# A change to a kernel

A Trainium2 kernel in Tile for eight cores. Each change is traced through the code before it is run; then its result is given, and at the end why.

## The inputs

From the reference program:

~~~python
kernel_name = 'mk_macaron_d1_jaxref_r8_8a8c38'
~~~

The reference program's inputs, by name, type and shape, before any split over the cores:

~~~text
L0_attn_hidden_states: bfloat16 [1, 1024, 512]
L0_attn_w_qkv: bfloat16 [1536, 512]
L0_attn_q_ln_w: bfloat16 [512]
L0_attn_q_ln_b: bfloat16 [512]
L0_attn_k_ln_w: bfloat16 [512]
L0_attn_k_ln_b: bfloat16 [512]
L0_attn_w_out: bfloat16 [512, 512]
L0_ffn_W_gate: bfloat16 [1376, 512]
L0_ffn_W_up: bfloat16 [1376, 512]
L0_ffn_W_down: bfloat16 [512, 1376]
~~~

## The kernel

This version passes the check below.

~~~python
import numpy as np
import ml_dtypes
from concourse import mybir
import concourse.bass as bass
from concourse.libnrt import PhysicalAddress, get_dma_mask_from_physical, logical_to_physical_core_id
from concourse.kernels.custom_comms.mesh import tile_mesh_alltoall_device
G = [list(range(8))]
MESH = ("core_a", "core_b", "hbm")
BF = mybir.dt.bfloat16
F32 = mybir.dt.float32
AF = mybir.ActivationFunctionType
AX = mybir.AxisListType
OP = mybir.AluOpType
EPS = 1e-5
NEG = -1.0e30
NT = 11
ACT_EVAC = 1
CUTS = (slice(0, 256), slice(256, 512))
TILES = (3, 2, 7, 1, 6, 5, 4)
LAST = TILES[-1]
FSTART = [0, 128, 256, 384, 512, 608, 736, 864, 992, 1120, 1248]
WD = ((0, 640), (608, 1120), (1120, 1376))
def input_shard_spec():
    return {
        "L0_attn_hidden_states": (None, MESH, None),
        "L0_attn_q_ln_w": (MESH,),
        "L0_attn_q_ln_b": (MESH,),
        "L0_attn_k_ln_w": (MESH,),
        "L0_attn_k_ln_b": (MESH,),
    }
def _consts():
    bf = ml_dtypes.bfloat16
    pos = np.arange(1024)
    krows = np.stack([pos // 128 * 128, pos // 128 * 128, pos % 128, pos % 128]).astype(np.float32)
    slopes = np.zeros((8, 4, 4), np.float32)
    for core in range(8):
        for h in range(4):
            sl = np.float32(2.0 ** (-(core * 4 + h + 1) / 4.0))
            hi = np.float32(bf(sl))
            slopes[core, :, h] = [hi, np.float32(bf(sl - hi))] * 2
    return krows.astype(bf), slopes
def units_of(i):
    if i == TILES[0]:
        return [(0,), (1,), (2,), (3,)]
    if i == LAST and i != 1:
        return [(0, 1), (2,), (3,)] if i < 4 else [(0,), (1,), (2,), (3,)]
    return [(0, 1), (2, 3)] if i < 4 else [(0,), (1,), (2,), (3,)]
def groups_of(i):
    if i == LAST:
        return [((0, 1), "pe"), ((2,), "pe"), ((3,), "pe")]
    return [((0, 1), "dma"), ((2, 3), "dma")]
def attention_order(tiles=TILES):
    S1 = [("s1", (t, u)) for t in tiles for u in range(len(units_of(t)))]
    order, late = [], []
    pe = dve = act = dma = 0.0
    slots, bfree = [0.0] * 3, [0.0] * 2
    prep_done = (5.0, 0.6, 4.0, 2.6)
    left = {g: sum(len(groups_of(t)) for t in tiles if t // 2 == g) for g in range(4)}
    opened = set()
    SEM = 0.12
    while S1 or late:
        cand = []
        if S1:
            t, u = S1[0][1]
            cand.append((max(pe, slots[0] if t != TILES[0] or u < 2 else 0.0, prep_done[t // 2]), 0, S1[0]))
        if late:
            r, nm, ar = late[0]
            if nm == "ptr":
                r = max(r, slots[0])
            elif ar[0] // 2 not in opened:
                r = max(r, bfree[0])
            cand.append((max(pe, r), 1, (nm, ar)))
        st, _, (nm, ar) = min(cand)
        order.append((nm, ar))
        t, u = ar
        n = 128 * (t + 1)
        w = n + 128 if t == 1 else n
        if nm == "s1":
            S1.pop(0)
            heads = units_of(t)[u]
            pe = st + (len(heads) * (w + 128)) / 1400.0 + 0.05
            in_b = t == TILES[0] and u >= 2
            if not in_b:
                slots.pop(0)
            dve = max(dve, pe + SEM) + 0.065 + len(heads) * w * 0.00104
            act = max(act, dve + SEM) + len(heads) * (0.16 + w * 0.000833)
            if not in_b:
                slots.append(act + SEM)
                slots.sort()
            for g, (hs, how) in enumerate(groups_of(t)):
                if hs[-1] == heads[-1]:
                    if how == "pe":
                        late.append((act + SEM - 0.3, "ptr", (t, g)))
                    else:
                        dma = max(dma + 0.35, act + 1.5) + len(hs) * w * 0.000875
                        late.append((dma + 1.2 + (0.35 if t == 6 else 0.0), "pv", (t, g)))
        elif nm == "ptr":
            late.pop(0)
            cols = len(groups_of(t)[u][0]) * w
            pe = st + cols * 0.00052
            pool = slots
            pool.pop(0)
            if u == ACT_EVAC:
                act = done = max(act, pe + SEM) + 0.16 + cols * 0.000833
            else:
                dve = done = max(dve, pe + SEM) + 0.065 + cols * 0.00052
            pool.append(done + SEM)
            pool.sort()
            late.append((done + SEM, "pv", ar))
        else:
            late.pop(0)
            pe = st + 0.03 * len(groups_of(t)[u][0]) * (w // 128)
            if t // 2 not in opened:
                opened.add(t // 2)
                bfree.pop(0)
            left[t // 2] -= 1
            if left[t // 2] == 0:
                order.append(("fin", (t // 2,)))
                dve = max(dve, pe + SEM) + 0.45
                bfree.append(dve + SEM)
                bfree.sort()
        late.sort()
    return order
def kernel(tc, ins, outs):
    nc = tc.nc
    x_in = ins["L0_attn_hidden_states"]
    wg, wu, wd = ins["L0_ffn_W_gate"], ins["L0_ffn_W_up"], ins["L0_ffn_W_down"]
    wqkv, wo = ins["L0_attn_w_qkv"], ins["L0_attn_w_out"]
    lnv = [ins["L0_attn_q_ln_w"], ins["L0_attn_q_ln_b"], ins["L0_attn_k_ln_w"], ins["L0_attn_k_ln_b"]]
    out = outs[0]
    krows_np, slopes_np = _consts()
    krows_d = nc.inline_tensor(krows_np, name="krows_table")
    slopes_d = nc.inline_tensor(slopes_np, name="slopes_table")
    pid = nc.gpsimd.partition_id()
    with tc.sbuf_pool(name="w", bufs=1) as wp, tc.sbuf_pool(name="t", bufs=2) as tp, \
            tc.psum_pool(name="ps", bufs=1) as pp, \
            tc.manual_schedule(engines={mybir.EngineType.PE, mybir.EngineType.Activation, mybir.EngineType.DVE}):
        def psA(name):
            return pp.tile([128, 2, 512], F32, name=name, tag="A", bufs=3)
        def psB(name, dt=F32, n=512):
            return pp.tile([128, n], dt, name=name, tag="B", bufs=2)
        x = wp.tile([128, 512], BF, name="x")
        nc.sync.dma_start(out=x[:], in_=x_in[0])
        nc.scalar.preload_act_table(AF.Sqrt)
        wz = wp.tile([128, 512], BF, name="wz")
        nc.vector.memset(wz[:], 0.0)
        ident_t = wp.tile([128, 128], BF, name="ident_t")
        mask_t = wp.tile([128, 128], BF, name="mask_t")
        ident, mask_qk = ident_t[:], mask_t[:]
        fw = ((0, 1376),)
        wgT = [wp.tile([128, 4, n], BF, name=f"wgT{i}") for i, (_, n) in enumerate(fw)]
        wuT = [wp.tile([128, 4, n], BF, name=f"wuT{i}") for i, (_, n) in enumerate(fw)]
        wdT = [wp.tile([128, n, 512], BF, name=f"wdT{i}") for i, n in enumerate((5, 4, 2))]
        wqT = [wp.tile([128, 4, 512], BF, name=f"wqT{i}") for i in range(3)]
        woT = wp.tile([128, 4, 512], BF, name="woT")
        wraw = wp.tile([128, NT, 512], BF, name="wraw")
        WG = ((0, 4, 0), (4, 4, 512), (8, 3, 1024))
        for f0, nf in ((0, 4), (4, 4), (8, 2)):
            nc.sync.dma_start(out=wraw[:, f0:f0 + nf, :],
                              in_=wg[128 * f0:128 * (f0 + nf), :].rearrange("(a p) d -> p a d", p=128))
        nc.sync.dma_start(out=wraw[0:96, 10, :], in_=wg[1280:1376, :])
        wb4 = wp.tile([4, 64], BF, name="wb4")
        for i in range(4):
            nc.sync.dma_start(out=wb4[i:i + 1, :], in_=lnv[i][:].unsqueeze(0))
        eps = wp.tile([128, 1], F32, name="eps")
        nc.gpsimd.memset(eps[:], EPS)
        eps4 = wp.tile([128, 1], F32, name="eps4")
        nc.gpsimd.memset(eps4[:], 64.0 * 4.0 * EPS)
        identf = wp.tile([128, 128], F32, name="identf")
        ident2 = wp.tile([128, 128], BF, name="ident2")
        ones = wp.tile([128, 128], F32, name="ones")
        mean_w = wp.tile([128, 1], BF, name="mean_w")
        nc.gpsimd.memset(mean_w[:], 1.0 / 512.0)
        zero = wp.tile([128, 128], F32, name="zero")
        nc.gpsimd.memset(zero[:], 0.0)
        for dst, fill, op in ((ident_t, 1.0, OP.not_equal), (ident2, 2.0, OP.not_equal), (mask_t, NEG, OP.is_ge),
                              (identf, 1.0, OP.not_equal)):
            nc.gpsimd.affine_select(out=dst[:], in_=zero[:], pattern=[[-1, 128]], compare_op=op, fill=fill, base=0,
                                    channel_multiplier=1)
        transposed_weights = [t[:] for t in (wuT[0], *wdT, *wqT)]
        with tc.collective(replica_groups=G, shared_outs=transposed_weights, sems=0, alternate_barrier_sems=True) as cc:
            cc.wait_entry_barrier(synchronizes=transposed_weights)
        nc.sync.dma_start_transpose(out=wuT[0][:], in_=wu[:, :])
        for i, (lo, hi) in enumerate(WD):
            nc.sync.dma_start_transpose(out=wdT[i][:], in_=wd[:, lo:hi])
        for i in range(3):
            nc.sync.dma_start_transpose(out=wqT[i][:], in_=wqkv[512 * i:512 * i + 512, :])
        wor = wp.tile([128, 4, 512], BF, name="wor")
        tc.keep_in_program_order(nc.sync.dma_start(out=wor[:], in_=wo[:, :].rearrange("(k p) d -> p k d", p=128)))
        fin = [wp.tile([128, 8, cs.stop - cs.start], BF, name=f"fin{c}") for c, cs in enumerate(CUTS)]
        vaug = wp.tile([128, 8, 4, 17], BF, name="vaug")
        nc.gpsimd.memset(vaug[:], 0.125)
        nc.gpsimd.memset(ones[:], 1.0)
        qz = wp.tile([128, 4, 8, 128], BF, name="qz")
        def warm(n):
            ps = psB("warm")
            for _ in range(n):
                nc.tensor.matmul(ps[:], lhsT=wz[:, 0:128], rhs=wz[:], start=True, stop=True)
        def wt_mm(g, c):
            f0, nf, lo = WG[g]
            ps = pp.tile([128, 2, 2, 512], BF, name=f"wt{g}{c}", tag="A", bufs=3)
            for d in range(2):
                for f in range(nf):
                    w = min(128, 1376 - lo - 128 * f)
                    nc.tensor.transpose(ps[:, 0, d, 128 * f:128 * f + w],
                                        wraw[0:w, f0 + f, 256 * c + 128 * d:256 * c + 128 * d + 128], ident[0:w, 0:w])
            return ps
        def wt_evac(ps, g, c):
            _, nf, lo = WG[g]
            n = min(128 * nf, 1376 - lo)
            dst, src = wgT[0][:, 2 * c:2 * c + 2, lo:lo + n], ps[:, 0, :, 0:n]
            if c == 0:
                nc.vector.tensor_copy(dst, src)
            else:
                nc.scalar.copy(dst, src)
        def stat_tiles(tag, parts):
            return (tp.tile([128, parts, 6], F32, name=f"st_{tag}", tag="st"),
                    tp.tile([128, 2], F32, name=f"mv_{tag}", tag=f"mv_{tag}"),
                    tp.tile([128, 1], F32, name=f"sd_{tag}", tag="sd"),
                    tp.tile([128, 1], F32, name=f"rs_{tag}", tag=f"rs_{tag}"))
        def rstd(t, e):
            st, mv, sd, rs = t
            nc.vector.bn_aggr(mv[:], st[:])
            nc.scalar.activation(sd[:], mv[:, 1:2], AF.Sqrt, bias=e[:])
            nc.vector.reciprocal(rs[:], sd[:])
            return mv, rs
        def normalize(dst, src, mv, rs):
            nc.vector.tensor_scalar(out=dst, in0=src, scalar1=mv[:, 0:1], scalar2=rs[:],
                                    op0=OP.subtract, op1=OP.mult)
        def transposed(src, tag, make=None, neg=()):
            dst = tp.tile([128, 4, 128], BF, name=f"xT_{tag}", tag="xT")
            for c in range(2):
                if make is not None:
                    make(c)
                ps = psB(f"tr_{tag}{c}", BF, 1024)
                for d in (2 * c, 2 * c + 1):
                    nc.tensor.transpose(ps[:, 128 * (d % 2):128 * (d % 2) + 128], src[:, 128 * d:128 * d + 128], ident)
                o = dst[:, 2 * c:2 * c + 2, :].rearrange("p a b -> p (a b)")
                if c in neg:
                    nc.vector.tensor_scalar(out=o, in0=ps[:, 0:256], scalar1=-1.0, scalar2=None, op0=OP.mult)
                else:
                    nc.vector.tensor_copy(o, ps[:, 0:256])
            return dst
        def ln_t(src, t, tag, e):
            xn = tp.tile([128, 512], BF, name=f"xn_{tag}", tag="xn")
            st, mv, sd, rs = t
            nc.vector.bn_aggr(mv[:], st[:])
            nc.scalar.activation(sd[:], mv[:, 1:2], AF.Sqrt, bias=e[:])
            xc = [tp.tile([128, 256], F32, name=f"xc{c}_{tag}", tag=f"xc{c}") for c in range(2)]
            nc.vector.tensor_scalar(out=xc[0][:], in0=src[0], scalar1=mv[:, 0:1], scalar2=None, op0=OP.subtract)
            nc.scalar.activation(xc[1][:], src[1], AF.Identity, scale=-1.0, bias=mv[:, 0:1])
            nc.vector.reciprocal(rs[:], sd[:])
            nc.vector.tensor_scalar(out=xn[:, 0:256], in0=xc[0][:], scalar1=rs[:], scalar2=None, op0=OP.mult)
            nc.scalar.activation(xn[:, 256:512], xc[1][:], AF.Copy, scale=rs[:])
            def make(c):
                pass
            return transposed(xn, tag, make, (1,))
        def gate_up(xT, tag, between=None, scale=None):
            hT = wp.tile([128, NT, 128], BF, name=f"hT_{tag}", tag="hT")
            groups = ((0, 4), (4, 4), (8, 3)) if tag == "a" else ((0, 4), (4, 4), (8, 2), (10, 1))
            ps = [None] * len(groups)
            def mm(g, wi, xT=xT, fs=None, ds=range(4)):
                f0, nf = groups[g]
                for fi in range(nf) if fs is None else fs:
                    w = (wgT, wuT)[wi][0]
                    c0 = FSTART[f0 + fi]
                    for d in ds:
                        nc.tensor.matmul(ps[g][:, wi, 128 * fi:128 * fi + 128], lhsT=w[:, d, c0:c0 + 128],
                                         rhs=xT[:, d, :], start=(d == 0), stop=(d == 3))
            def act(g):
                f0, nf = groups[g]
                n = 128 * nf
                hv = hT[:, f0:f0 + nf, :]
                if scale is not None:
                    rb = scale[:].unsqueeze(1).to_broadcast([128, nf, 128])
                    sc = [tp.tile([128, 4, 128], F32, name=f"sc{k}_{g}", tag=f"sc{k}") for k in range(2)]
                    sg = tp.tile([128, 4, 128], BF, name=f"sg_{tag}{g}", tag="sg")
                    for k in range(2):
                        nc.vector.tensor_tensor(out=sc[k][:, 0:nf, :], in0=ps[g][:, k, 0:n].rearrange("p (a b) -> p a b", b=128),
                                                in1=rb, op=OP.mult)
                    nc.scalar.activation(sg[:, 0:nf, :], sc[0][:, 0:nf, :], AF.Silu)
                    nc.vector.tensor_tensor(out=hv, in0=sg[:, 0:nf, :], in1=sc[1][:, 0:nf, :], op=OP.mult)
                    return
                sg = tp.tile([128, 512], BF, name=f"sg_{tag}{g}", tag="sg")
                nc.scalar.activation(sg[:, 0:n], ps[g][:, 0, 0:n], AF.Silu)
                nc.vector.tensor_tensor(out=hT[:, f0:f0 + nf, :].rearrange("p a b -> p (a b)"), in0=sg[:, 0:n],
                                        in1=ps[g][:, 1, 0:n], op=OP.mult)
            for g in range(len(groups)):
                ps[g] = psA(f"gu_{tag}{g}")
            if tag == "a":
                mm(0, 0), mm(1, 0), mm(2, 0)
                warm(2)
                for g in range(3):
                    mm(g, 1), act(g)
            else:
                for ds in ((0, 1), (2, 3)):
                    for wi in range(2):
                        mm(0, wi, xT, (0,), ds)
                mm(0, 0, xT, (1,))
                between[0]()
                mm(0, 0, xT, (2,))
                xN = between[1]()
                mm(0, 0, xT, (3,)), mm(0, 1, xT, (1, 2, 3)), act(0)
                scale = None
                for g in range(1, len(groups)):
                    mm(g, 0, xN), mm(g, 1, xN), act(g)
            return hT
        def down_mm(y, hT, cs, f, **kw):
            k = 96 if f == 4 else 128
            i, j = (0, f) if f < 5 else (1, f - 5) if f < 9 else (2, f - 9)
            nc.tensor.matmul(y[:, 0:cs.stop - cs.start], lhsT=hT[0:k, f, :], rhs=wdT[i][0:k, j, cs], **kw)
        def down(hT, ys, fs):
            for c, y in enumerate(ys):
                if fs[0] == 0:
                    nc.tensor.matmul(y[:, 0:256], lhsT=ident2[:], rhs=x[:, 256 * c:256 * c + 256], start=True, stop=False)
                for f in fs:
                    down_mm(y, hT, slice(256 * c, 256 * c + 256), f, start=False, stop=(f == 10))
        def residual(dst, y, resid, c, st=None):
            nc.vector.scalar_tensor_tensor(out=dst[:, 256 * c:256 * c + 256], in0=y[:, 0:256], scalar=0.5,
                                           in1=resid[:, 256 * c:256 * c + 256], op0=OP.mult, op1=OP.add)
            if st is not None:
                nc.vector.bn_stats(st[:, c, :], dst[:, 256 * c:256 * c + 256])
        kT = wp.tile([128, 1024], BF, name="kT")
        nc.gpsimd.memset(kT[64:128, :], 0.0)
        nc.gpsimd.dma_start(out=kT[64:68, :], in_=krows_d[:, :])
        slopes = wp.tile([128, 4], F32, name="slopes")
        nc.gpsimd.dma_start(out=slopes[64:68, :], in_=slopes_d[bass.ds(pid, 1)].rearrange("o p h -> (o p) h"))
        nc.gpsimd.tensor_scalar(out=wb4[0:2, :], in0=wb4[0:2, :], scalar1=0.25, scalar2=None, op0=OP.mult)
        hm = wp.tile([64, 4], F32, name="hm")
        nc.gpsimd.memset(hm[:], 1.0)
        for base, cm, step in ((0, 1, -16), (15, -1, 16)):
            nc.gpsimd.affine_select(out=hm[:], in_=hm[:], pattern=[[step, 4]], compare_op=OP.is_ge, fill=0.0, base=base,
                                    channel_multiplier=cm)
        x1 = wp.tile([128, 512], F32, name="x1")
        ta = stat_tiles("a", 1)
        nc.vector.bn_stats(ta[0][:, 0, :], x[:])
        warm(8)
        w0 = [wt_mm(0, 0), wt_mm(0, 1)]
        xTa = ln_t([x[:, 0:256], x[:, 256:512]], ta, "a", eps)
        for g, c in ((0, 0), (0, 1), (1, 0), (1, 1), (2, 0), (2, 1)):
            wt_evac(w0[c] if g == 0 else wt_mm(g, c), g, c)
        nc.scalar.preload_act_table(AF.Silu)
        nc.vector.memset(qz[:], 0.0)
        for h in range(4):
            rows = qz[64:68, h, :, :].rearrange("p a b -> p (a b)")
            nc.vector.tensor_scalar(out=rows, in0=rows, scalar1=slopes[64:68, h:h + 1], scalar2=None, op0=OP.add)
        hT = gate_up(xTa, "a")
        wbp = psB("wbp", BF, 1024)
        nc.tensor.transpose(wbp[0:64, 0:4], wb4[:], ident[0:4, 0:4])
        wbc = wp.tile([64, 4], F32, name="wbc")
        nc.scalar.copy(wbc[:], wbp[0:64, 0:4])
        nc.scalar.preload_act_table(AF.Sqrt)
        ys = [psA(f"y_a{c}")[:, 0, :] for c in range(2)]
        for fs in ((0, 1, 2, 3, 4), (5, 6, 7, 8), (9, 10)):
            down(hT, ys, fs)
        tb = stat_tiles("b", 2)
        for c in range(2):
            nc.vector.bn_stats(tb[0][:, c, :], ys[c][:, 0:256])
        warm(5)
        mvb = tb[1]
        nc.vector.bn_aggr(mvb[:], tb[0][:])
        xcb = tp.tile([128, 512], BF, name="xcb", tag="xn")
        nc.vector.tensor_scalar(out=xcb[:, 0:256], in0=ys[0][:, 0:256], scalar1=mvb[:, 0:1], scalar2=None, op0=OP.subtract)
        nc.scalar.activation(xcb[:, 256:512], ys[1][:, 0:256], AF.Identity, scale=-1.0, bias=mvb[:, 0:1])
        c8, n8, r8, epsq = [wp.tile([128, 1], F32, name=nm) for nm in ("c8", "n8", "r8", "epsq")]
        nc.scalar.activation(c8[:], mvb[:, 1:2], AF.Sqrt, scale=64.0, bias=eps4[:])
        m1, nm1 = wp.tile([128, 1], F32, name="m1"), wp.tile([128, 1], F32, name="nm1")
        nc.vector.tensor_scalar(out=nm1[:], in0=mvb[:, 0:1], scalar1=-0.5, scalar2=None, op0=OP.mult)
        nc.vector.tensor_scalar(out=epsq[:], in0=mvb[:, 1:2], scalar1=4.0 * EPS, scalar2=EPS, op0=OP.add, op1=OP.mult)
        nc.vector.tensor_scalar(out=n8[:], in0=c8[:], scalar1=-1.0, scalar2=None, op0=OP.mult)
        xT2 = transposed(xcb, "b", neg=(1,))
        nc.vector.reciprocal(r8[:], c8[:])
        nc.vector.tensor_scalar(out=m1[:], in0=mvb[:, 0:1], scalar1=0.5, scalar2=None, op0=OP.mult)
        wqh = wp.tile([64, 2, 4], F32, name="wqh")
        for a in range(2):
            nc.vector.tensor_scalar(out=wqh[:, a, :], in0=hm[:], scalar1=wbc[:, a:a + 1], scalar2=2.0 * a - 1.0, op0=OP.mult,
                                    op1=OP.mult)
        for c in range(2):
            nc.scalar.activation(x1[:, 256 * c:256 * c + 256], ys[c][:, 0:256], AF.Identity, scale=0.5, bias=nm1[:])
        send = wp.tile([128, 8, 64], BF, name="send")
        sendk = wp.tile([128, 8, 64], BF, name="sendk")
        sendv = wp.tile([128, 8, 64], BF, name="sendv")
        recv = wp.tile([128, 8, 64], BF, name="recv")
        recvk = wp.tile([128, 8, 64], BF, name="recvk")
        recvv = wp.tile([128, 8, 64], BF, name="recvv")
        cls, stt, psq = [], [], []
        for i in range(3):
            if i == 0:
                psq.append([psA("qkv0")[:, 0, :], psB("qkv0b")])
            else:
                psq.append([psA(f"qkv{i}")[:, 0, :]])
            for lo, n in ((0, 256), (256, 256)) if i == 0 else ((0, 512),):
                for d in range(4):
                    nc.tensor.matmul(psq[i][lo // 256][:, 0:n], lhsT=xT2[:, d, :], rhs=wqT[i][:, d, lo:lo + n],
                                     start=(d == 0), stop=(d == 3))
        warm(2)
        womp = psB("wom_ps")
        for d in range(4):
            for k in range(4):
                nc.tensor.matmul(womp[:, d:d + 1], lhsT=wor[:, k, 128 * d:128 * d + 128], rhs=mean_w[:], start=(k == 0),
                                 stop=(k == 3))
        for i in range(2):
            cls.append(tp.tile([128, 512], (F32, BF)[i], name=f"cl{i}", tag=f"cl{i}", bufs=1))
            stt.append(stat_tiles(f"qk{i}", 1))
        def clip(i):
            for lo, n in ((0, 256), (256, 256)) if i == 0 else ((0, 512),):
                nc.vector.tensor_scalar(out=cls[i][:, lo:lo + n], in0=psq[i][lo // 256][:, 0:n], scalar1=c8[:], scalar2=n8[:],
                                        op0=OP.min, op1=OP.max)
        def stats(i):
            nc.vector.bn_stats(stt[i][0][:, 0, :], cls[i][:])
        def aggr(i):
            nc.vector.bn_aggr(stt[i][1][:], stt[i][0][:])
            nc.scalar.activation(stt[i][2][:], stt[i][1][:, 1:2], AF.Sqrt, bias=epsq[:])
        def split(t):
            return t[:].rearrange("p (s c) -> p s c", c=64)
        vs = wp.tile([128, 512], BF, name="vs")
        cq = wp.tile([128, 512], F32, name="cq")
        clip(0), stats(0), aggr(0)
        nc.scalar.activation(cq[:], cls[0][:], AF.Identity, scale=-1.0, bias=stt[0][1][:, 0:1])
        clip(1)
        nc.vector.reciprocal(stt[0][3][:], stt[0][2][:])
        nc.scalar.activation(send[:], split(cq), AF.Copy, scale=stt[0][3][:])
        stats(1), aggr(1)
        nc.vector.reciprocal(stt[1][3][:], stt[1][2][:])
        nc.vector.tensor_scalar(out=sendk[:], in0=split(cls[1]), scalar1=stt[1][1][:, 0:1], scalar2=stt[1][3][:],
                                op0=OP.subtract, op1=OP.mult)
        wom, womb = wp.tile([128, 4], F32, name="wom"), wp.tile([128, 4], BF, name="womb")
        nc.scalar.activation(vs[:], psq[2][0][:, 0:512], AF.Copy, scale=r8[:])
        nc.vector.tensor_copy(wom[:], womp[:, 0:4])
        nc.vector.tensor_copy(womb[:], wom[:])
        nc.vector.tensor_scalar(out=sendv[:].rearrange("p s c -> p (s c)"), in0=vs[:], scalar1=1.0, scalar2=-1.0, op0=OP.min,
                                op1=OP.max)
        nc.scalar.preload_act_table(AF.Exp)
        xfer = [(recv, send), (recvk, sendk), (recvv, sendv)]
        with tc.collective(replica_groups=G, shared_outs=[dst[:] for dst, _ in xfer], sems=3) as cc:
            incs = [cc.remote_dma_broadcast_einops(dst[:], src[:], remote_sem=sem, rearrange="R p S f -> S p R f")
                    for sem, (dst, src) in zip(cc.sems, xfer)]
            for sem, inc, (dst, _) in zip(cc.sems, incs, xfer):
                cc.wait_inc(sem, inc, acquire=[dst[:]])
        woR = wp.tile([128, 4, 512], BF, name="woR")
        nc.sync.dma_start_transpose(out=woR[:], in_=wo[:, :])
        qt = wp.tile([64, 8, 128], BF, name="qt")
        psg, psks = [], []
        for g in range(2):
            ps = psB(f"psq{g}", BF, 1024)
            psg.append(ps)
            for r in range(4):
                nc.tensor.transpose(ps[0:64, 128 * r:128 * r + 128], recv[:, 4 * g + r, :], ident)
            for r0, nr in ((0, 2), (2, 2)) if g == 0 else ((0, 4),):
                ps = pp.tile([128, 2048], BF, name=f"psk{g}{r0}", tag="A", bufs=3)
                psks.append(ps)
                for r in range(nr):
                    nc.tensor.transpose(ps[0:64, 128 * r:128 * r + 128], recvk[:, 4 * g + r0 + r, :], ident)
        nc.scalar.activation(kT[0:64, 0:256], psks[0][0:64, 0:256], AF.Identity, scale=wbc[:, 2:3], bias=wbc[:, 3:4])
        nc.scalar.activation(kT[0:64, 512:1024], psks[2][0:64, 0:512], AF.Identity, scale=wbc[:, 2:3], bias=wbc[:, 3:4])
        def flat(t):
            return t.rearrange("p a b -> p (a b)")
        def expand(eng, r2, src, heads=range(4)):
            for h in heads:
                ins = eng.tensor_scalar(out=flat(qz[0:64, h, 2 * r2:2 * r2 + 2, :]), in0=src, scalar1=wqh[:, 0, h:h + 1],
                                        scalar2=wqh[:, 1, h:h + 1], op0=OP.mult, op1=OP.add)
                if eng is nc.gpsimd:
                    tc.keep_in_program_order(ins)
        nc.scalar.copy(flat(qt[:, 4:8, :]), psg[1][0:64, 0:512])
        expand(nc.vector, 1, psg[0][0:64, 256:512], (0, 1))
        nc.vector.tensor_scalar(out=kT[0:64, 256:512], in0=psks[1][0:64, 0:256], scalar1=wbc[:, 2:3], scalar2=wbc[:, 3:4],
                                op0=OP.mult, op1=OP.add)
        nc.vector.tensor_copy(flat(qt[:, 0:4, :]), psg[0][0:64, 0:512])
        nc.gpsimd.tensor_copy(vaug[:, :, :, 0:16], recvv[:].rearrange("p r (h d) -> p r h d", h=4))
        expand(nc.gpsimd, 1, flat(qt[:, 2:4, :]), (2, 3))
        expand(nc.gpsimd, 3, flat(qt[:, 6:8, :]))
        expand(nc.gpsimd, 2, flat(qt[:, 4:6, :]))
        expand(nc.gpsimd, 0, flat(qt[:, 0:2, :]))
        for d in range(4):
            nc.gpsimd.tensor_scalar(out=woT[:, d, :], in0=woR[:, d, :], scalar1=wom[:, d:d + 1], scalar2=None, op0=OP.subtract)
        att = wp.tile([128, 8, 64], BF, name="att")
        negm, os_, probs, pts = {}, {}, {}, {}
        def s1(i, u):
            heads = units_of(i)[u]
            in_b = i == TILES[0] and u >= 2
            ps = psB(f"s1_{i}_{u}") if in_b else psA(f"s1_{i}_{u}")
            subs = [(1, ps[:, 0, :].rearrange("p (h c) -> p h c", h=2)), (0, ps[:, 1, 0:256].rearrange("p (h c) -> p h c", h=2))] \
                if i == 1 else [(i, ps[:] if len(heads) == 2 else ps[:].unsqueeze(1) if in_b else ps[:].rearrange("p a b -> p (a b)").unsqueeze(1))]
            for t, sc in subs:
                n = 128 * (t + 1)
                for hh, h in enumerate(heads):
                    for k0 in range(0, n, 512):
                        k1 = min(n, k0 + 512)
                        nc.tensor.matmul(sc[:, hh, k0:k1], lhsT=qz[:, h, t, :], rhs=kT[:, k0:k1], start=True, stop=k1 < n)
                    nc.tensor.matmul(sc[:, hh, n - 128:n], lhsT=ident, rhs=mask_qk, start=False, stop=True)
            gi = [g for g, (hs, _) in enumerate(groups_of(i)) if heads[-1] in hs][0]
            ghs, how = groups_of(i)[gi]
            if heads[0] == ghs[0]:
                probs[(i, gi)] = tp.tile([128, 2048], BF, name=f"p{i}_{gi}", tag="p", bufs=4)
                pts[(i, gi)] = tp.tile([128, 2048], BF, name=f"pt{i}_{gi}", tag="pt", bufs=6)
            last = i == LAST and gi == len(groups_of(i)) - 1
            if last:
                p_end, pt_end = wp.tile([128, 256], BF, name="p_end"), wp.tile([128, 256], BF, name="pt_end")
                probs["end"], pts["end"] = p_end, pt_end
            p = probs[(i, gi)]
            for t, sc in subs:
                nm = tp.tile([128, 2], F32, name=f"negm{t}_{u}", tag="negm", bufs=5)
                for hh, h in enumerate(heads):
                    negm[t, h] = nm[:, hh:hh + 1]
                nc.vector.tensor_reduce(nm[:, 0:len(heads)], sc[:, :, 0:128 * (t + 1)], axis=AX.X, op=OP.max, negate=True)
            for t, sc in subs:
                n = 128 * (t + 1)
                for hh, h in enumerate(heads):
                    o = ghs.index(h) * n + (512 if (i, t) == (1, 0) else 0)
                    m = n - 256 if last else n
                    nc.scalar.activation(p[:, o:o + m], sc[:, hh, 0:m], AF.Exp, bias=negm[t, h])
                    if last:
                        nc.scalar.activation(p_end[:], sc[:, hh, m:n], AF.Exp, bias=negm[t, h])
            if how == "dma" and heads[-1] == ghs[-1]:
                m = 768 if i == 1 else len(ghs) * 128 * (i + 1)
                nc.sync.dma_start_transpose(out=pts[(i, gi)][:, 0:m].rearrange("p (b q) -> p b q", q=128), in_=p[:, 0:m])
        def keep_warm(g):
            for _ in range(2):
                nc.tensor.matmul(os_[g][:, 256:512], lhsT=ident, rhs=kT[:, 0:256], start=True, stop=True)
        def ptr(i, gi):
            m = len(groups_of(i)[gi][0]) * 128 * (i + 1)
            parts = [((i, gi), m - 256), ("end", 256)] if gi == len(groups_of(i)) - 1 else [((i, gi), m)]
            for key, m in parts:
                if len(parts) == 2 and key != "end":
                    ps = psB(f"pt{i}_{gi}_ps{m}", BF, 1024)
                else:
                    ps = pp.tile([128, 2048], BF, name=f"pt{i}_{gi}_ps{m}", tag="A", bufs=3)
                for b in range(m // 128):
                    nc.tensor.transpose(ps[:, 128 * b:128 * b + 128], probs[key][:, 128 * b:128 * b + 128], ident)
                if gi == ACT_EVAC:
                    nc.scalar.copy(pts[key][:, 0:m], ps[:, 0:m])
                else:
                    nc.vector.tensor_copy(pts[key][:, 0:m], ps[:, 0:m])
            if gi == 0 and LAST // 2 in os_:
                for _ in range(4):
                    nc.tensor.matmul(os_[LAST // 2][:, 256:512], lhsT=ident, rhs=kT[:, 0:256], start=True, stop=True)
        def pv(i, gi):
            if i // 2 not in os_:
                os_[i // 2] = psB(f"o{i // 2}")
            pt = pts[(i, gi)]
            b = 0
            for t in (1, 0) if i == 1 else (i,):
                for h in groups_of(i)[gi][0]:
                    c = 68 * (t % 2) + 17 * h
                    for j in range(t + 1):
                        if i == LAST and gi == len(groups_of(i)) - 1 and j == t - 1:
                            pt, b = pts["end"], 0
                        nc.tensor.matmul(os_[i // 2][:, c:c + 17], lhsT=pt[:, 128 * b:128 * b + 128],
                                         rhs=vaug[:, j, h, :], start=(j == 0), stop=(j == t))
                        b += 1
        pending = []
        def flush():
            while pending:
                pending.pop(0)()
        def fin_o(g):
            ov = os_[g][:, 0:136].rearrange("p (t a) -> p t a", t=8)
            ri = tp.tile([128, 8], F32, name=f"ri{g}", tag="ri")
            nc.vector.reciprocal(ri[:], ov[:, :, 16])
            pending.append(lambda: nc.vector.tensor_tensor(
                out=att[:, 2 * g:2 * g + 2, :].rearrange("p t (h d) -> p (t h) d", h=4), in0=ov[:, :, 0:16],
                in1=ri[:].unsqueeze(2).to_broadcast([128, 8, 16]), op=OP.mult))
        for name, args in attention_order():
            {"s1": s1, "ptr": ptr, "pv": pv, "fin": fin_o}[name](*args)
            if name == "pv" and args in ((3, 0), (2, 0), (6, 0)):
                keep_warm(args[0] // 2)
            if name in ("s1", "ptr"):
                flush()
        flush()
        nc.scalar.preload_act_table(AF.Sqrt)
        yos = [psA(f"yo{c}")[:, 0, :] for c in range(2)]
        for c in range(2):
            nc.tensor.matmul(yos[c][:, 0:256], lhsT=identf[:], rhs=x1[:, 256 * c:256 * c + 256], start=True, stop=False)
        arec = wp.tile([128, 8, 64], BF, name="arec")
        tile_mesh_alltoall_device(tc, arec[:], att[:], "R p S f -> S p R f", replica_groups=G)
        aT = transposed(arec[:].rearrange("p r f -> p (r f)"), "o")
        x2 = wp.tile([128, 512], F32, name="x2")
        tcs = stat_tiles("c", 2)
        _, mvc, sdc, rsc = tcs
        xcc = tp.tile([128, 512], BF, name="xcc", tag="xn")
        xTc = tp.tile([128, 4, 128], BF, name="xT_c", tag="xT")
        for c in range(2):
            cs = slice(256 * c, 256 * c + 256)
            for d in range(4):
                nc.tensor.matmul(yos[c][:, 0:256], lhsT=aT[:, d, :], rhs=woT[:, d, cs], start=False, stop=(d == 3))
            (nc.vector.tensor_copy if c == 0 else nc.scalar.copy)(xcc[:, cs], yos[c][:, 0:256])
            if c == 0:
                nc.vector.bn_stats(tcs[0][:, c, :], yos[c][:, 0:256])
        m2 = wp.tile([128, 1], F32, name="m2")
        for c in range(2):
            ps = psB(f"tr_c{c}", BF, 1024)
            for d in (2 * c, 2 * c + 1):
                nc.tensor.transpose(ps[:, 128 * (d % 2):128 * (d % 2) + 128], xcc[:, 128 * d:128 * d + 128], ident)
            nc.vector.tensor_copy(xTc[:, 2 * c:2 * c + 2, :].rearrange("p a b -> p (a b)"), ps[:, 0:256])
            if c == 0:
                nc.vector.bn_stats(tcs[0][:, 1, :], yos[1][:, 0:256])
        nc.vector.bn_aggr(mvc[:], tcs[0][:])
        nc.scalar.activation(sdc[:], mvc[:, 1:2], AF.Sqrt, bias=eps[:])
        nc.scalar.preload_act_table(AF.Silu)
        nc.vector.reciprocal(rsc[:], sdc[:])
        diag = wp.tile([128, 128], F32, name="diag")
        nc.vector.tensor_scalar(out=diag[:], in0=identf[:], scalar1=rsc[:], scalar2=None, op0=OP.mult)
        rsb = wp.tile([128, 128], F32, name="rsb")
        def row_mean():
            for d in range(4):
                nc.tensor.matmul(yos[0][:, 256:257], lhsT=aT[:, d, :], rhs=womb[:, d:d + 1], start=(d == 0), stop=(d == 3))
            nc.vector.tensor_tensor(out=m2[:], in0=m1[:], in1=yos[0][:, 256:257], op=OP.add)
            for c in range(2):
                nc.scalar.activation(x2[:, 256 * c:256 * c + 256], yos[c][:, 0:256], AF.Identity, bias=m2[:])
        def spread():
            ps = psB("rsb_ps")
            nc.tensor.matmul(ps[:, 0:128], lhsT=ones[:], rhs=diag[:], start=True, stop=True)
            xN = tp.tile([128, 4, 128], BF, name="xN", tag="xT")
            for h in (slice(0, 2), slice(2, 4)):
                nc.vector.tensor_tensor(out=xN[:, h, :], in0=xTc[:, h, :], in1=ps[:, 0:128].unsqueeze(1).to_broadcast([128, 2, 128]),
                                        op=OP.mult)
            nc.scalar.copy(rsb[:], ps[:, 0:128])
            return xN
        hT = gate_up(xTc, "c", (row_mean, spread), rsb)
        x3 = [wp.tile([128, cs.stop - cs.start], BF, name=f"x3_{c}") for c, cs in enumerate(CUTS)]
        y = [psB("y_c0"), psB("y_c1")]
        for c, fs in ((0, range(11)), (1, range(11))):
            cs = CUTS[c]
            for f in fs:
                down_mm(y[c], hT, cs, f, start=(f == 0), stop=(f == 10))
            if fs[-1] == 10:
                nc.vector.scalar_tensor_tensor(out=x3[c][:], in0=y[c][:, 0:cs.stop - cs.start], scalar=0.5, in1=x2[:, cs],
                                               op0=OP.mult, op1=OP.add)
        with tc.collective(replica_groups=G, shared_outs=[f_[:] for f_ in fin], sems=len(CUTS)) as cc:
            for arm in tc.SwitchCoreId([mybir.EngineType.Pool, mybir.EngineType.SP], n=512):
                node, rank = arm.node_id_4, arm.logical % 8
                first = arm.logical - rank
                phys = [logical_to_physical_core_id(first + r, node) for r in range(8)]
                pa = PhysicalAddress.from_phys(phys[0], node_id=node)
                masks = [get_dma_mask_from_physical(p, phys[0]) for p in phys]
                for c in range(len(CUTS)):
                    cc.remote_dma(fin[c][:, rank, :], x3[c][:], remote_sem=cc.sems[c], pid=pa.pnc, routing_id=pa.rid,
                                  dma_engine_mask=masks[rank])
                for c, cs in enumerate(CUTS) if rank == 0 else ():
                    cc.wait_inc(cc.sems[c], sum(bin(m).count("1") for m in masks), acquire=[fin[c][:]])
                    nc.sync.dma_start(out=out[0].rearrange("(r p) d -> p r d", p=128)[:, :, cs],
                                      in_=fin[c][:])
~~~

## The check

Each version is built for the chip and then run in the instruction-level simulator with its race detector on. The run must end, and the outputs must be finite and agree with the reference within bounds. A version can fail by a data race, a semaphore race, a deadlock, NaN or inf, wrong values, a read of memory that it has not written, or a refusal by the build. The simulator fills memory that was never written with NaN and refuses most reads of bytes that still belong to an earlier tile. Tile gives a tile its slot at its first write; tiles of one tag take their slots in the order in which the code first writes them, while other ready work may be reordered; a deadlock over slots is found when the kernel is built.

## Change 1, to the kernel above

~~~diff
--- before.py
+++ after.py
@@ -16,7 +16,7 @@
 NT = 11
 ACT_EVAC = 1
 CUTS = (slice(0, 256), slice(256, 512))
-TILES = (3, 2, 7, 1, 6, 5, 4)
+TILES = (3, 1, 2, 7, 6, 5, 4)
 LAST = TILES[-1]
 FSTART = [0, 128, 256, 384, 512, 608, 736, 864, 992, 1120, 1248]
 WD = ((0, 640), (608, 1120), (1120, 1376))
~~~

### Trace

1. The diff has one hunk. `TILES` goes from `(3, 2, 7, 1, 6, 5, 4)` to `(3, 1, 2, 7, 6, 5, 4)`. It alters the `S1` order in `attention_order`, and so the emitted order of s1, ptr, pv and fin. Touched are PSUM tags A (3 slots) and B (2 slots), SBUF tags `p` (4), `pt` (6) and `negm` (5), and the reads of `qz`, `kT` and `vaug`. `TILES[0]` stays 3 and `LAST` stays 4, so `units_of` and `groups_of` return the same values.

2. Does tile 1 read its `qz` pair too early? Tile 1 reads `qz[:, h, 1, :]` and `qz[:, h, 0, :]`, pair 0, written by `expand(nc.gpsimd, 0, flat(qt[:, 0:2, :]))`, the last expand on Pool. Those writes are emitted before any s1, so Tile orders the read. The expand needs only `qt` and `wqh`, produced earlier on DVE and ACT; Pool waits for nothing in the attention loop. PE merely stalls, which `prep_done` models as 5.0.

3. The order function run by hand (PE time). Tile 3: four s1 from 0.6, PE ends at 2.63, and the pvs become ready at 6.73 and 7.97. s1(1,0) starts at 5.0, s1(1,1) at 5.78, s1(2,0) at 6.56. Then pv(3,0) at 7.34 opens group 1, s1(2,1) runs at 7.97, pv(3,1) at 8.75, s1(7,0..2) from 8.99 to 11.80. pv(1,0) at 11.80 opens group 0 and leaves `bfree` empty.

4. Can `bfree[0]` be read on the empty list? The next late entries are pv(1,1) at 12.24, then pv(2,0) at 13.26 and pv(2,1) at 14.28; their groups are open. pv(1,1) brings `left[0]` to 0 (tile 0 is not in `TILES`, so it began at 2) and appends one entry. pv(7,0) is ready only at 17.86, after fin(1). No IndexError arises.

5. B slots in the middle. `s1_3_2` and `s1_3_3` hold both first; `os_[1]` and `os_[0]` follow them and need only ACT's exps, already earlier in the order. No third B tile is written while groups 1 and 0 are both open: fin(0) precedes s1(7,3), fin(1) follows pv(2,1) and precedes s1(6,1).

6. `fin_o` leaves its multiply in `pending`. Could PE wait for a slot whose last reader comes behind a DVE instruction that waits for PE? After fin(0) comes s1(7,3), after fin(1) s1(6,1), and each ends in `flush()`. The next B writer, pv(7,0) at 17.89, is emitted later than both multiplies.

7. The tail is the sharper place, because `ptr(4, 2)` takes a B tile through `if len(parts) == 2 and key != "end"`, beside `os_[2]`. That needs `os_[3]` finished first. Continuing: pv(7,1) at 21.22, pv(6,0) at 23.04, s1(4,1) at 23.46, s1(4,2) at 24.42. Then s1(4,3) could start at 25.11 while pv(6,1) can at 25.03, so pv(6,1) goes first and fin(3) is emitted. s1(4,3) follows at 25.45, just ahead of ptr(4,0) at 25.50, and flushes the multiply. ptr(4,2) comes only after s1(4,3); at most `os_[2]` is then live. Closed.

8. `pt` slots: the first six tiles are (3,0),(3,1),(1,0),(1,1),(2,0),(2,1). (7,0) needs pv(3,0) and (7,1) needs pv(3,1), both emitted before s1(7,0). (6,0) and (6,1) need pv(1,*), emitted before s1(6,0). (5,0) and (5,1) need pv(2,*), emitted before s1(5,0). Before tile 4, `p` is released by DMA transposes that wait on those and on the exps that write it. No cycle.

9. `negm`: a tile 1 unit writes two tiles, then ACT reads them; five slots cover one unit, and the older readers are earlier in ACT's order.

10. Does `keep_warm` destroy sums? It starts a group in columns 256:512 of an `os_` bank. The Trainium skill's PSUM page says `first_mm` clears bits over the whole bank, not data. It is emitted after a complete `pv`, each of whose groups ended with `stop`, and later ones open with `start`. After pv(2,0) group 1 is still unfinished, so the tile is live.

11. Results: `fin_o(0)` runs after pv(1,0) and pv(1,1) fill 136 columns; `fin_o(1)` after tiles 3 and 2. `att` rows are the same set, and arithmetic within each tile is unchanged.

12. No fault is found. The riskiest new point is the B slot at ptr(4,2), closed by pv(6,1) and its fin preceding s1(4,3). The forecast is a pass, with a longer PE stall before tile 1.

Verdict before the run: it passes the check (chance of passing: 88 in 100).

### Result

The version passed the check.

## Why change 1 passed

A near version deadlocked:

~~~text
concourse.bass_interp.DeadlockException: Deadlock detected!
Tile pt4_2_ps384_988 (needed by I-989, InstMatmult from kernel.py::529) is waiting for a slot of tag 'B' of pool 'ps' (bufs=2); all of that tag's slots are held by o0_981, o2_912.
If the tiles on a line above must be live at the same time, raise bufs= for their tag or give some of them another tag.
Core 0, ins I-990, InstMatmult from kernel.py::529 deadlocked waiting for instruction I-989, InstMatmult from kernel.py::529 to start in instruction I-990
Core 0, ins I-991, InstMatmult from kernel.py::529 deadlocked waiting for instruction I-990, InstMatmult from kernel.py::529 to start in instruction I-991
[cut]
~~~

From that version to this one:

~~~diff
--- before.py
+++ after.py
@@ -17,5 +17,5 @@
 ACT_EVAC = 1
 CUTS = (slice(0, 256), slice(256, 512))
-TILES = (3, 2, 7, 6, 5, 1, 4)
+TILES = (3, 1, 2, 7, 6, 5, 4)
 LAST = TILES[-1]
 FSTART = [0, 128, 256, 384, 512, 608, 736, 864, 992, 1120, 1248]
~~~

The easiest break is the B-tagged tile in `ptr(4, 2)`: `if len(parts) == 2 and key != "end"` takes `psB`, where `bufs=2`. By the code, `attention_order` does not model this: `if nm == "ptr": r = max(r, slots[0])` consults the A slots, not `bfree`.

The near version's message shows the break. `pt4_2_ps384` waits for tag B while `o0` and `o2` hold both slots. `o2` cannot finish first, since `pv(4, 2)` needs this transpose. With tile 1 sixth in `TILES`, group 0 is opened late; replayed through `attention_order`, that version has `pv(1, 0)` at 24.69 and `ptr(4, 2)` next at 24.96, while `pv(1, 1)`, the last write into `o0` before its `fin`, is ready only at 25.51. So `pv(1, 1)` stands behind the transpose on PE, whose order `tc.manual_schedule` keeps.

Here `TILES = (3, 1, 2, 7, 6, 5, 4)` finishes group 0 early: modelled `pv(1, 0)` at 11.80 and `pv(1, 1)` at 12.24, then `fin`. Before the tail `pv(6, 1)` (25.03) precedes `s1(4, 3)` (25.45), so `fin(3)` and its `flush()` come before `ptr(4, 2)`. At most `o2` is live then, and one B slot is free.

The deciding rule is the message's: a tile waits until a slot of its tag is free. The model's timing, not a lock, keeps it satisfied.

On a chip. No chip run of this version is shown, and a pass in the simulator leaves that open.

The trace in hindsight. Step 7 decided it and found the real risk; its claim that at most `os_[2]` is live holds.

False numbers, none changing the order: step 3, pvs "ready at 6.73": the first is 6.72. Step 3, "s1(2,1) runs at 7.97": its slot frees at 7.96. Step 7, "ptr(4,0) at 25.50": it is ready at 25.54 and, after `s1(4, 3)`, starts at 26.05.

Step 8 leaves out tile 4's `pt` slots; that the kernel was built without a deadlock settles them. The four extra matmuls in `ptr` are not examined either, but this order emits none: `ptr(4, 0)` comes before `pv(5, 0)`, which is ready at 26.37, so `LAST // 2 in os_` is still false. No timing is shown for the longer PE stall forecast in step 12.

To carry over. When a tile order is changed, replay the generated order and count the live tiles of each PSUM tag at every allocation the order model does not charge, among them here the B tile in `ptr(4, 2)`.
